# Sync-engine load and store ordering in a raw-semaphore graph-attention kernel, with the Sync loop re-peeled

A Trainium2 kernel in raw Bass, reviewed for correctness before it was run.

## The reference

~~~python
import numpy as np
import jax
import jax.numpy as jnp
def _softmax(x, axis=-1):
    return jax.nn.softmax(x, axis=axis)
def _gelu(x):
    return jax.nn.gelu(x, approximate=True)
def _silu(x):
    return jax.nn.silu(x)
def _sigmoid(x):
    return jax.nn.sigmoid(x)
def _layernorm(x, axis=-1, eps=1e-5):
    m = jnp.mean(x, axis=axis, keepdims=True)
    v = jnp.var(x, axis=axis, keepdims=True)
    return (x - m) / jnp.sqrt(v + eps)
def _scatter_add(tgt, idx, src, axis=0):
    return tgt.at[idx].add(src)
def _segment_sum(src, seg, n):
    return jax.ops.segment_sum(src, seg, n)
kernel_name = 'mk_adj_seq_d1_adj_512_ac7c18'
def setup_inputs(seed: int = 0):
    np.random.seed(seed)
    _w = jnp.asarray
    def _rec_inputs():
        import jax
        import jax.numpy as jnp
        _gk = jax.random.key(seed)
        x = 7.22e-05 + 1 * jax.random.normal(jax.random.fold_in(_gk, 1), (32, 512, 512), jnp.float32)
        _w = (1.0 + jnp.arange(512, dtype=jnp.float32)) ** -0.5
        _w = _w / _w.mean()
        _pij = jnp.clip(0.0078125 * _w[:, None] * _w[None, :], 0.0, 1.0)
        _a = jax.random.uniform(jax.random.fold_in(_gk, 2), (32, 512, 512)) < _pij
        adj = _a.astype(jnp.int32)
        return x, adj
    x, adj = _rec_inputs()
    def _L0_gnn_setup():
        import jax, jax.numpy as jnp
        import numpy as np
        import math
        D = 512
        B, L = (8, 2048)
        EPS = 1e-05
        def layer_norm(y, gamma, beta):
            mu = jnp.mean(y, axis=-1, keepdims=True)
            var = jnp.mean(jnp.square(y - mu), axis=-1, keepdims=True)
            return (y - mu) * jax.lax.rsqrt(var + EPS) * gamma + beta
        key = jax.random.key(seed)
        ks = jax.random.split(key, 8)
        s = 1.0 / math.sqrt(D)
        x = jax.random.normal(ks[0], (B, L, D), dtype=jnp.float32)
        adj = jax.random.randint(ks[1], (B, L, L), 0, 2, dtype=jnp.int32)
        Wq = jax.random.normal(ks[2], (D, D), dtype=jnp.float32) * s
        Wk = jax.random.normal(ks[3], (D, D), dtype=jnp.float32) * s
        Wv = jax.random.normal(ks[4], (D, D), dtype=jnp.float32) * s
        Wo = jax.random.normal(ks[5], (D, D), dtype=jnp.float32) * s
        bo = jnp.zeros((D,), dtype=jnp.float32)
        gamma = jnp.ones((D,), dtype=jnp.float32)
        beta = jnp.zeros((D,), dtype=jnp.float32)
        return {'x': x, 'adj': adj, 'Wq': Wq, 'Wk': Wk, 'Wv': Wv, 'Wo': Wo, 'bo': bo, 'gamma': gamma, 'beta': beta}
    _L0_gnn_all = _L0_gnn_setup()
    _L0_gnn_in = {k: v for k, v in _L0_gnn_all.items() if k in ('Wq', 'Wk', 'Wv', 'Wo', 'bo', 'gamma', 'beta', )}
    del _L0_gnn_all
    return {
        "x": x,
        "adj": adj,
        "L0_gnn_Wq": _L0_gnn_in["Wq"],
        "L0_gnn_Wk": _L0_gnn_in["Wk"],
        "L0_gnn_Wv": _L0_gnn_in["Wv"],
        "L0_gnn_Wo": _L0_gnn_in["Wo"],
        "L0_gnn_bo": _L0_gnn_in["bo"],
        "L0_gnn_gamma": _L0_gnn_in["gamma"],
        "L0_gnn_beta": _L0_gnn_in["beta"],
    }
def reference(x, adj, L0_gnn_Wq, L0_gnn_Wk, L0_gnn_Wv, L0_gnn_Wo, L0_gnn_bo, L0_gnn_gamma, L0_gnn_beta):
    import jax
    import jax.numpy as jnp
    def _L0_gnn_ref(x, adj, Wq, Wk, Wv, Wo, bo, gamma, beta):
        import jax, jax.numpy as jnp
        import numpy as np
        import math
        D = 512
        B, L = (8, 2048)
        EPS = 1e-05
        def layer_norm(y, gamma, beta):
            mu = jnp.mean(y, axis=-1, keepdims=True)
            var = jnp.mean(jnp.square(y - mu), axis=-1, keepdims=True)
            return (y - mu) * jax.lax.rsqrt(var + EPS) * gamma + beta
        d_out = Wq.shape[1]
        scale = 1.0 / math.sqrt(d_out)
        Q = x @ Wq
        K = x @ Wk
        V = x @ Wv
        sc = jnp.einsum('bld,bmd->blm', Q, K) * scale
        mask = adj == 0
        sc = jnp.where(mask, -jnp.inf, sc)
        all_inf = jnp.all(mask, axis=-1, keepdims=True)
        sc = jnp.where(all_inf, 0.0, sc)
        w = jax.nn.softmax(sc, axis=-1)
        out = jnp.einsum('blm,bmd->bld', w, V)
        y = x + out @ Wo + bo
        return layer_norm(y, gamma, beta)
    x = _L0_gnn_ref(x, adj, L0_gnn_Wq, L0_gnn_Wk, L0_gnn_Wv, L0_gnn_Wo, L0_gnn_bo, L0_gnn_gamma, L0_gnn_beta)
    return x
_drawn_inputs = setup_inputs
def setup_inputs(seed=0):
    import zlib
    import numpy as np
    out = dict(_drawn_inputs(seed))
    spreads = {'L0_gnn_bo': (0.0, 0.1), 'L0_gnn_gamma': (1.0, 0.2), 'L0_gnn_beta': (0.0, 0.1)}
    factors = {}
    for name, (base, spread) in spreads.items():
        noise = np.random.default_rng([zlib.crc32(name.encode()), seed]).standard_normal(out[name].shape)
        drawn = base * np.exp(spread * noise) if base else spread * noise
        out[name] = jnp.asarray(drawn.astype(out[name].dtype))
    for name, factor in factors.items():
        out[name] = (out[name] * factor).astype(out[name].dtype)
    return out
~~~

## The kernel before

This version failed with a semaphore race:

~~~text
SemaphoreRace: SP (I-67) increments semaphore 107:x_loaded from 16 to 32 and is not ordered after Pool (I-2132)'s wait for it >= 16, which can be met by SP (I-64) (incremented it to 16) and also by this update: on hardware the wait may pass after either.
~~~

~~~python
from contextlib import ExitStack
import concourse.bass as bass
from concourse import mybir
F32 = mybir.dt.float32
F32R = mybir.dt.float32r
I32 = mybir.dt.int32
ALU = mybir.AluOpType
ACT = mybir.ActivationFunctionType
P = 128
EPS = 1e-5
MASKED = -(2.0 ** 126)
def graph_attention(nc, xT, x, adj, wqT, wkT, wvT, wo, bo, gamma, beta, out):
    B, L, D = x.shape
    C = D // P
    R = L // P
    assert L == D and C == R and B % 2 == 0
    SCALE = float(D) ** -0.5
    STEPS = R
    x_rows = x.rearrange("b (i p) d -> b p i d", p=P)
    adj_rows = adj.rearrange("b (i p) m -> b p i m", p=P)
    out_rows = out.rearrange("b (i p) d -> b p i d", p=P)
    with ExitStack() as ctx:
        def sb(name, shape, dt=F32):
            return ctx.enter_context(nc.sbuf_tensor(name, shape, dt))
        def sem(name):
            return ctx.enter_context(nc.semaphore(name))
        def split_pair(name):
            return sb(name + "_hi", [P, C, D], F32R), sb(name + "_lo", [P, C, D], F32R)
        m_qk = split_pair("m_qk")
        m_vo = split_pair("m_vo")
        x_t = [split_pair(f"x_t{k}") for k in range(2)]
        q_t = split_pair("q_t")
        v = [split_pair(f"v{k}") for k in range(2)]
        p_t = split_pair("p_t")
        x_t_raw = sb("x_t_raw", [P, C, L])
        adj_raw = sb("adj_raw", [P, R, L], I32)
        mask_add = sb("mask_add", [P, R, L])
        probs = sb("probs", [P, R, L])
        resid = [sb(f"resid{k}", [P, R, D]) for k in range(2)]
        y = [sb(f"y{k}", [P, R, D]) for k in range(2)]
        gamma_bc = sb("gamma_bc", [P, D])
        beta_bc = sb("beta_bc", [P, D])
        bo_bc = sb("bo_bc", [P, D])
        ident = sb("ident", [P, P])
        neg_max = sb("neg_max", [P, 2, R])
        row_sum = sb("row_sum", [P, 2, R])
        row_inv = sb("row_inv", [P, 2, R])
        stats = sb("stats", [P, 2, R, 6])
        mean_var = sb("mean_var", [P, 2, R, 2])
        var_eps = sb("var_eps", [P, 2, R])
        rstd = sb("rstd", [P, 2, R])
        neg_mean_rstd = sb("neg_mean_rstd", [P, 2, R])
        neg_mean = sb("neg_mean", [P, 2, R])
        minus_half = sb("minus_half", [P, R])
        minus_one = sb("minus_one", [P, R])
        eps = sb("eps", [P, R])
        wait_slot = sb("wait_slot", [P, 1])
        banks = [ctx.enter_context(nc.psum_tensor(f"bank{k}", [P, 512], F32)) for k in range(8)]
        w_loaded = [sem(f"w_loaded{k}") for k in range(4)]
        ln_loaded = sem("ln_loaded")
        xt_loaded = sem("xt_loaded")
        adj_loaded = sem("adj_loaded")
        x_loaded = sem("x_loaded")
        w_hi = sem("w_hi")
        w_lo = sem("w_lo")
        m_ps = sem("m_ps")
        m_hi = sem("m_hi")
        m_lo = sem("m_lo")
        xt_hi = sem("xt_hi")
        xt_lo = sem("xt_lo")
        q_ps = sem("q_ps")
        q_hi = sem("q_hi")
        q_lo = sem("q_lo")
        v_ps = sem("v_ps")
        v_hi = sem("v_hi")
        v_lo = sem("v_lo")
        s_ps = sem("s_ps")
        mask_ready = sem("mask_ready")
        masked = sem("masked")
        exp_done = sem("exp_done")
        pt_ps = sem("pt_ps")
        pt_hi = sem("pt_hi")
        pt_lo = sem("pt_lo")
        o_ps = sem("o_ps")
        inv_ready = sem("inv_ready")
        resid_ready = sem("resid_ready")
        y_ready = sem("y_ready")
        stats_ready = sem("stats_ready")
        moments_ready = sem("moments_ready")
        rstd_step = sem("rstd_step")
        z_ready = sem("z_ready")
        scaled = sem("scaled")
        out_ready = sem("out_ready")
        stored = sem("stored")
        ident_zero = sem("ident_zero")
        ident_ready = sem("ident_ready")
        const_ready = sem("const_ready")
        w_raw = [resid[0], resid[1], y[0], y[1]]
        w_src = [wqT, wkT, wvT, wo]
        w_part = [v[0], v[1], p_t, q_t]
        def half_of(group):
            return banks[4 * (group % 2):4 * (group % 2) + 4]
        block = ctx.enter_context(nc.Block())
        @block.sync
        def _(sp):
            def load_xt(b):
                sp.dma_start(x_t_raw[:], xT[b]).then_inc(xt_loaded, 16)
            def load_adj(b):
                sp.dma_start(adj_raw[:], adj_rows[b]).then_inc(adj_loaded, 16)
            def load_x(b, par):
                sp.dma_start(resid[par][:], x_rows[b]).then_inc(x_loaded, 16)
            def store(b, par):
                sp.wait_ge(out_ready, STEPS * b + STEPS)
                sp.dma_start(out_rows[b], y[par][:]).then_inc(stored, 16)
            def graph(b, par, ahead=2, behind=True):
                if ahead >= 1:
                    sp.wait_ge(mask_ready, b + 1)
                    load_adj(b + 1)
                    if behind:
                        sp.wait_ge(y_ready, STEPS * b)
                    load_x(b + 1, 1 - par)
                if ahead >= 2:
                    sp.wait_ge(xt_lo, STEPS * b + 2 * STEPS)
                    load_xt(b + 2)
                if behind:
                    store(b - 1, 1 - par)
            for k in range(4):
                sp.dma_start(w_raw[k][:], w_src[k].rearrange("(c p) n -> p c n", p=P)).then_inc(w_loaded[k], 16)
                if k == 1:
                    load_xt(0)
            for row, tile in ((gamma, gamma_bc), (beta, beta_bc), (bo, bo_bc)):
                sp.dma_start(tile[:], row.rearrange("(a d) -> a d", a=1).broadcast_to([P, D])).then_inc(ln_loaded, 16)
            load_adj(0)
            sp.wait_ge(xt_lo, STEPS)
            load_xt(1)
            sp.wait_ge(w_lo, 4)
            load_x(0, 0)
            graph(0, 0, behind=False)
            with sp.Fori(1, B - 3, 2) as b:
                graph(b, 1)
                graph(b + 1, 0)
            graph(B - 3, 1)
            graph(B - 2, 0, ahead=1)
            graph(B - 1, 1, ahead=0)
            store(B - 1, 1)
            sp.wait_ge(stored, 16 * B)
        @block.tensor
        def _(pe):
            def product(bank, a, a_cols, b, signal):
                (a_hi, a_lo), (b_hi, b_lo) = a, b
                for c in range(C):
                    pe.matmul(bank[:], a_hi[:, c, a_cols], b_hi[:, c, :], start=(c == 0), stop=False)
                    pe.matmul(bank[:], a_hi[:, c, a_cols], b_lo[:, c, :], start=False, stop=False)
                    last = pe.matmul(bank[:], a_lo[:, c, a_cols], b_hi[:, c, :], start=False, stop=(c == C - 1))
                last.then_inc(signal, 1)
            def cols(k):
                return slice(P * k, P * k + P)
            def scores(b, par, first):
                pe.wait_ge(q_lo, STEPS * b + STEPS)
                if not first:
                    pe.wait_ge(v_lo, STEPS * b + STEPS)
                for i in range(R):
                    product(half_of(par)[i], q_t, cols(i), x_t[par], s_ps)
            def queries(b, par, first=False):
                pe.wait_ge(xt_lo, STEPS * b + STEPS)
                if first:
                    pe.wait_ge(v_lo, STEPS)
                else:
                    pe.wait_ge(y_ready, STEPS * b - STEPS)
                for e in range(C):
                    product(half_of(par)[e], m_qk, cols(e), x_t[par], q_ps)
            def transposes(b, par):
                for i in range(R):
                    pe.wait_ge(exp_done, STEPS * b + i + 1)
                    for j in range(R):
                        last = pe.transpose(half_of(par)[i][:, cols(j)], probs[:, i, cols(j)], ident[:])
                    last.then_inc(pt_ps, 1)
            def values(b, par, half):
                for m in range(R):
                    if half == par:
                        pe.wait_ge(q_lo, STEPS * b + m + 1)
                    product(half_of(half)[m], x_t[par], cols(m), m_vo, v_ps)
            def attend(b, par):
                p_hi, p_lo = p_t
                v_hi_part, v_lo_part = v[par]
                for i in range(R):
                    pe.wait_ge(pt_lo, STEPS * b + i + 1)
                    bank = half_of(par)[i]
                    for j in range(R):
                        at = slice(P * j, P * j + P)
                        pe.matmul(bank[:], p_hi[:, i, at], v_hi_part[:, j, :], start=(j == 0), stop=False)
                        pe.matmul(bank[:], p_hi[:, i, at], v_lo_part[:, j, :], start=False, stop=False)
                        last = pe.matmul(bank[:], p_lo[:, i, at], v_hi_part[:, j, :], start=False, stop=(j == R - 1))
                    last.then_inc(o_ps, 1)
            pe.wait_ge(w_lo, 2)
            for d in range(C):
                product(half_of(0)[d], w_part[0], cols(d), w_part[1], m_ps)
            pe.wait_ge(w_lo, 4)
            for d in range(C):
                product(half_of(1)[d], w_part[2], cols(d), w_part[3], m_ps)
            pe.wait_ge(m_lo, C)
            pe.wait_ge(xt_lo, STEPS)
            for e in range(C):
                product(half_of(0)[e], m_qk, cols(e), x_t[0], q_ps)
            pe.wait_ge(m_lo, 2 * C)
            values(0, 0, 1)
            def graph(b, par, first=False, last=False):
                scores(b, par, first)
                if not last:
                    queries(b + 1, 1 - par, first=first)
                if first:
                    pe.wait_ge(ident_ready, 1)
                transposes(b, par)
                if not last:
                    values(b + 1, 1 - par, 1 - par)
                attend(b, par)
            graph(0, 0, first=True)
            with pe.Fori(1, B - 1, 2) as b:
                graph(b, 1)
                graph(b + 1, 0)
            graph(B - 1, 1, last=True)
        @block.scalar
        def _(act):
            def high(dst, src, signal):
                act.activation(dst, src, ACT.Copy).then_inc(signal, 1)
            def split_xt(b, par):
                act.wait_ge(xt_loaded, 16 * b + 16)
                for c in range(C):
                    high(x_t[par][0][:, c, :], x_t_raw[:, c, :], xt_hi)
            def exponentials(b, par, first=False):
                if not first:
                    act.wait_ge(pt_ps, STEPS * b)
                for i in range(R):
                    act.wait_ge(masked, STEPS * b + i + 1)
                    act.activation(probs[:, i, :], half_of(par)[i][:], ACT.Exp, bias=neg_max[:, par, i:i + 1],
                                   scale=-1.0, accum_out=row_sum[:, par, i:i + 1]).then_inc(exp_done, 1)
            def normalise(b, par):
                act.wait_ge(rstd_step, 4 * b + 4)
                for i in range(R):
                    act.activation(y[par][:, i, :], y[par][:, i, :], ACT.Identity,
                                   bias=neg_mean_rstd[:, par, i:i + 1], scale=rstd[:, par, i:i + 1]).then_inc(z_ready, 1)
            def high_q(b, par):
                for e in range(C):
                    act.wait_ge(q_ps, STEPS * b + e + 1)
                    high(q_t[0][:, e, :], half_of(par)[e][:], q_hi)
            def high_v(b, par, half):
                for m in range(R):
                    act.wait_ge(v_ps, STEPS * b + m + 1)
                    high(v[par][0][:, m, :], half_of(half)[m][:], v_hi)
            def high_pt(b, par):
                for i in range(R):
                    act.wait_ge(pt_ps, STEPS * b + i + 1)
                    high(p_t[0][:, i, :], half_of(par)[i][:], pt_hi)
            for k in range(2):
                act.wait_ge(w_loaded[k], 16)
                high(w_part[k][0][:], w_raw[k][:], w_hi)
            split_xt(0, 0)
            for k in range(2, 4):
                act.wait_ge(w_loaded[k], 16)
                high(w_part[k][0][:], w_raw[k][:], w_hi)
            for k, m in enumerate((m_qk, m_vo)):
                for d in range(C):
                    act.wait_ge(m_ps, C * k + d + 1)
                    high(m[0][:, d, :], half_of(k)[d][:], m_hi)
            high_q(0, 0)
            high_v(0, 0, 1)
            split_xt(1, 1)
            def graph(b, par, ahead=2, behind=True):
                exponentials(b, par, first=not behind)
                if behind:
                    normalise(b - 1, 1 - par)
                if ahead >= 1:
                    high_q(b + 1, 1 - par)
                if ahead >= 2:
                    act.wait_ge(s_ps, STEPS * b + STEPS)
                    split_xt(b + 2, par)
                high_pt(b, par)
                if ahead >= 1:
                    high_v(b + 1, 1 - par, 1 - par)
            graph(0, 0, behind=False)
            with act.Fori(1, B - 3, 2) as b:
                graph(b, 1)
                graph(b + 1, 0)
            graph(B - 3, 1)
            graph(B - 2, 0, ahead=1)
            graph(B - 1, 1, ahead=0)
            normalise(B - 1, 1)
        @block.vector
        def _(dve):
            def low(dst, src, high_part, signal):
                dve.tensor_tensor(dst, src, high_part.bitcast(F32), ALU.subtract).then_inc(signal, 1)
            def split_xt(b, par):
                for c in range(C):
                    dve.wait_ge(xt_hi, STEPS * b + c + 1)
                    low(x_t[par][1][:, c, :], x_t_raw[:, c, :], x_t[par][0][:, c, :], xt_lo)
            def additive_mask(b):
                dve.wait_ge(adj_loaded, 16 * b + 16)
                dve.tensor_scalar(mask_add[:], adj_raw[:], 0.0, MASKED, ALU.is_equal, ALU.mult).then_inc(mask_ready, 1)
            def hold_wait():
                dve.memset(wait_slot[:], 0.0)
            def mask_scores(b, par, i):
                if i == 0:
                    dve.wait_ge(mask_ready, b + 1)
                dve.wait_ge(s_ps, STEPS * b + i + 1)
                hold_wait()
                bank = half_of(par)[i]
                dve.tensor_tensor_reduce(bank[:], bank[:], mask_add[:, i, :], -SCALE, 3.0e38, ALU.add, ALU.min,
                                         neg_max[:, par, i:i + 1]).then_inc(masked, 1)
            def moments(b, par, i):
                dve.wait_ge(y_ready, STEPS * b + i + 1)
                dve.bn_stats(stats[:, par, i, :], y[par][:, i, :]).then_inc(stats_ready, 1)
                dve.wait_ge(stats_ready, STEPS * b + i + 1)
                hold_wait()
                dve.bn_aggr(mean_var[:, par, i, :], stats[:, par, i, :]).then_inc(moments_ready, 1)
            def low_q(b, par):
                for e in range(C):
                    dve.wait_ge(q_hi, STEPS * b + e + 1)
                    low(q_t[1][:, e, :], half_of(par)[e][:], q_t[0][:, e, :], q_lo)
            def low_v(b, par, half):
                for m in range(R):
                    dve.wait_ge(v_hi, STEPS * b + m + 1)
                    low(v[par][1][:, m, :], half_of(half)[m][:], v[par][0][:, m, :], v_lo)
            def low_pt(b, par):
                for i in range(R):
                    dve.wait_ge(pt_hi, STEPS * b + i + 1)
                    low(p_t[1][:, i, :], half_of(par)[i][:], p_t[0][:, i, :], pt_lo)
            def outputs(b, par, reuse):
                dve.wait_ge(exp_done, STEPS * b + STEPS)
                dve.reciprocal(row_inv[:, par, :], row_sum[:, par, :]).then_inc(inv_ready, 1)
                dve.wait_ge(inv_ready, b + 1)
                dve.wait_ge(resid_ready, STEPS * b + STEPS)
                if reuse:
                    dve.wait_ge(stored, 16 * b - 16)
                for i in range(R):
                    dve.wait_ge(o_ps, STEPS * b + i + 1)
                    dve.scalar_tensor_tensor(y[par][:, i, :], half_of(par)[i][:], row_inv[:, par, i:i + 1],
                                             resid[par][:, i, :], ALU.mult, ALU.add).then_inc(y_ready, 1)
            for k in range(2):
                dve.wait_ge(w_hi, k + 1)
                low(w_part[k][1][:], w_raw[k][:], w_part[k][0][:], w_lo)
            split_xt(0, 0)
            for k in range(2, 4):
                dve.wait_ge(w_hi, k + 1)
                low(w_part[k][1][:], w_raw[k][:], w_part[k][0][:], w_lo)
            for k, m in enumerate((m_qk, m_vo)):
                for d in range(C):
                    dve.wait_ge(m_hi, C * k + d + 1)
                    low(m[1][:, d, :], half_of(k)[d][:], m[0][:, d, :], m_lo)
            additive_mask(0)
            low_q(0, 0)
            low_v(0, 0, 1)
            split_xt(1, 1)
            def graph(b, par, ahead=2, behind=True, reuse=True):
                for i in range(R):
                    mask_scores(b, par, i)
                    if behind:
                        moments(b - 1, 1 - par, i)
                if ahead >= 1:
                    low_q(b + 1, 1 - par)
                    additive_mask(b + 1)
                if ahead >= 2:
                    split_xt(b + 2, par)
                low_pt(b, par)
                if ahead >= 1:
                    low_v(b + 1, 1 - par, 1 - par)
                outputs(b, par, reuse)
            graph(0, 0, behind=False, reuse=False)
            graph(1, 1, reuse=False)
            with dve.Fori(2, B - 2, 2) as b:
                graph(b, 0)
                graph(b + 1, 1)
            graph(B - 2, 0, ahead=1)
            graph(B - 1, 1, ahead=0)
            for i in range(R):
                moments(B - 1, 1, i)
        @block.gpsimd
        def _(pool):
            pool.memset(minus_half[:], -0.5).then_inc(const_ready, 1)
            pool.memset(minus_one[:], -1.0).then_inc(const_ready, 1)
            pool.memset(eps[:], EPS).then_inc(const_ready, 1)
            pool.memset(ident[:], 0.0).then_inc(ident_zero, 1)
            pool.wait_ge(ident_zero, 1)
            pool.affine_select(out=ident[:], in_=ident[:], compare_op=ALU.not_equal, fill=1.0, base=0,
                               pattern=[[-1, P]], channel_multiplier=1).then_inc(ident_ready, 1)
            pool.wait_ge(const_ready, 3)
            pool.wait_ge(ln_loaded, 48)
            def residual(b, par):
                pool.wait_ge(x_loaded, 16 * b + 16)
                for i in range(R):
                    pool.tensor_tensor(resid[par][:, i, :], resid[par][:, i, :], bo_bc[:], ALU.add).then_inc(resid_ready, 1)
            def deviation(b, par):
                pool.wait_ge(moments_ready, STEPS * b + STEPS)
                pool.tensor_tensor(var_eps[:, par, :], mean_var[:, par, :, 1], eps[:], ALU.add).then_inc(rstd_step, 1)
                pool.wait_ge(rstd_step, 4 * b + 1)
                pool.tensor_tensor(rstd[:, par, :], var_eps[:, par, :], minus_half[:], ALU.pow).then_inc(rstd_step, 1)
                pool.tensor_tensor(neg_mean[:, par, :], mean_var[:, par, :, 0], minus_one[:], ALU.mult).then_inc(rstd_step, 1)
                pool.wait_ge(rstd_step, 4 * b + 3)
                pool.tensor_tensor(neg_mean_rstd[:, par, :], neg_mean[:, par, :], rstd[:, par, :], ALU.mult).then_inc(rstd_step, 1)
            def affine(b, par):
                for i in range(R):
                    pool.wait_ge(z_ready, STEPS * b + i + 1)
                    pool.tensor_tensor(y[par][:, i, :], y[par][:, i, :], gamma_bc[:], ALU.mult).then_inc(scaled, 1)
                for i in range(R):
                    pool.wait_ge(scaled, STEPS * b + i + 1)
                    pool.tensor_tensor(y[par][:, i, :], y[par][:, i, :], beta_bc[:], ALU.add).then_inc(out_ready, 1)
            residual(0, 0)
            with pool.Fori(0, B - 2, 2) as b:
                residual(b + 1, 1)
                deviation(b, 0)
                affine(b, 0)
                residual(b + 2, 0)
                deviation(b + 1, 1)
                affine(b + 1, 1)
            residual(B - 1, 1)
            deviation(B - 2, 0)
            affine(B - 2, 0)
            deviation(B - 1, 1)
            affine(B - 1, 1)
def kernel(x, adj, L0_gnn_Wq, L0_gnn_Wk, L0_gnn_Wv, L0_gnn_Wo, L0_gnn_bo, L0_gnn_gamma, L0_gnn_beta):
    import numpy as np
    import concourse.bacc as bacc
    from concourse.bass_utils import run_bass_kernel_spmd
    x = np.asarray(x)
    B, L, D = x.shape
    arrays = {
        "xT": np.ascontiguousarray(x.transpose(0, 2, 1).reshape(B, D // P, P, L).transpose(0, 2, 1, 3)),
        "x": np.ascontiguousarray(x),
        "adj": np.ascontiguousarray(np.asarray(adj)),
        "wqT": np.ascontiguousarray(np.asarray(L0_gnn_Wq).T),
        "wkT": np.ascontiguousarray(np.asarray(L0_gnn_Wk).T),
        "wvT": np.ascontiguousarray(np.asarray(L0_gnn_Wv).T),
        "wo": np.ascontiguousarray(np.asarray(L0_gnn_Wo)),
        "bo": np.ascontiguousarray(np.asarray(L0_gnn_bo)),
        "gamma": np.ascontiguousarray(np.asarray(L0_gnn_gamma)),
        "beta": np.ascontiguousarray(np.asarray(L0_gnn_beta)),
    }
    nc = bacc.Bacc("TRN2", target_bir_lowering=False, num_devices=1)
    args = [nc.dram_tensor(f"in_{n}", a.shape, mybir.dt.from_np(a.dtype), kind="ExternalInput").ap() for n, a in arrays.items()]
    out = nc.dram_tensor("out_y", x.shape, F32, kind="ExternalOutput").ap()
    graph_attention(nc, *args, out)
    r = run_bass_kernel_spmd(nc, [{f"in_{n}": a for n, a in arrays.items()}], core_ids=[0])
    return r.results[0]["out_y"]
~~~

## The change

The kernel computes masked graph attention with residual and layer norm for 32 graphs, software-pipelined over five engines with hand-written semaphores. This version makes each residual load wait until the Pool engine has finished the previous graph's residual, so only one `x_loaded` transfer can count towards a Pool wait. Each output store waits for the previous store to land, so `stored` rises in a fixed order. The Sync program peels graph 1, whose store has no predecessor, and graph B-4, so the remaining graphs pair up in the loop.

~~~diff
--- before.py
+++ after.py
@@ -108,23 +108,26 @@
             def load_adj(b):
                 sp.dma_start(adj_raw[:], adj_rows[b]).then_inc(adj_loaded, 16)
             def load_x(b, par):
                 sp.dma_start(resid[par][:], x_rows[b]).then_inc(x_loaded, 16)
-            def store(b, par):
+            def store(b, par, first=False):
+                if not first:
+                    sp.wait_ge(stored, 16 * b)
                 sp.wait_ge(out_ready, STEPS * b + STEPS)
                 sp.dma_start(out_rows[b], y[par][:]).then_inc(stored, 16)
-            def graph(b, par, ahead=2, behind=True):
+            def graph(b, par, ahead=2, behind=True, second=False):
                 if ahead >= 1:
                     sp.wait_ge(mask_ready, b + 1)
                     load_adj(b + 1)
+                    sp.wait_ge(resid_ready, STEPS * b + STEPS)
                     if behind:
                         sp.wait_ge(y_ready, STEPS * b)
                     load_x(b + 1, 1 - par)
                 if ahead >= 2:
                     sp.wait_ge(xt_lo, STEPS * b + 2 * STEPS)
                     load_xt(b + 2)
                 if behind:
-                    store(b - 1, 1 - par)
+                    store(b - 1, 1 - par, first=second)
             for k in range(4):
                 sp.dma_start(w_raw[k][:], w_src[k].rearrange("(c p) n -> p c n", p=P)).then_inc(w_loaded[k], 16)
                 if k == 1:
                     load_xt(0)
@@ -135,11 +138,13 @@
             load_xt(1)
             sp.wait_ge(w_lo, 4)
             load_x(0, 0)
             graph(0, 0, behind=False)
-            with sp.Fori(1, B - 3, 2) as b:
-                graph(b, 1)
-                graph(b + 1, 0)
+            graph(1, 1, second=True)
+            with sp.Fori(2, B - 4, 2) as b:
+                graph(b, 0)
+                graph(b + 1, 1)
+            graph(B - 4, 0)
             graph(B - 3, 1)
             graph(B - 2, 0, ahead=1)
             graph(B - 1, 1, ahead=0)
             store(B - 1, 1)
~~~

## The check

The check is the build for the chip, then a run in the instruction-level simulator with its race detector on. The run must end, and the outputs must be finite and agree with the reference within bounds. The ways it can end:

A. it passes
B. a data race: two accesses to the same memory (SBUF, PSUM or DRAM) that nothing orders, a PSUM bank conflict among them
C. a semaphore race: a wait that different increments can meet, or an increment or clear that is not ordered with a wait and can change what the wait sees
D. deadlock or hang: instructions wait on each other for ever, whether the build finds the cycle, the simulator stops, or the run times out
E. NaN or inf turns up in an output or on the way
F. wrong values: finite, but they differ from the reference by more than the check allows
G. a read of memory that was never written or still holds another tile's data, or an access out of bounds
H. the build refuses the kernel: no space, an operand or instruction that the hardware rules do not allow, or a check of the builder such as low-precision accumulation
I. the chip stops the program with an error

## The review, before the run

The numbers used are B=32, R=C=STEPS=4.

**`x_loaded`.** Pool waits for `16 * b + 16` in `residual(b)` and then raises `resid_ready`. SP now runs `sp.wait_ge(resid_ready, STEPS * b + STEPS)` before `load_x(b + 1, 1 - par)`. The next increment is therefore ordered after Pool's wait, which closes the reported race. The tile itself is free through `y_ready >= 4b`, or through `w_lo >= 4` for graph 0.

**`stored`, the place deserving least trust.** DVE `outputs(b)` waits `16 * b - 16`, which is met by store b-2. Store b-1 is not ordered after that DVE wait, because DVE may reach it late. SP now waits `stored >= 16*(b-1)` before issuing store b-1, so store b-2 has landed before any further increment begins. The threshold can only first be met by store b-2. This is the same producer-ordered pattern as `w_hi`, where ACT's second increment is not ordered after DVE's first wait. Those increments came before the earlier report and were not flagged. The remaining doubt is whether the detector credits this ordering for DMA increments.

**Other DMA semaphores.**
- `load_xt(b+2)` follows `xt_lo >= 4b+8`, hence ACT's wait for transfer b+1.
- `load_adj(b+1)` follows `mask_ready >= b+1`, hence DVE's `adj_loaded` wait.
- `ln_loaded` is waited on only at its total of 48.
- Each weight has its own semaphore.

**Sync trip counts.** The sequence is graph 0, graph 1, the loop b=2..26 by 2 (graphs 2..27), then 28, 29, 30, 31. Parities match. The last `load_xt` is 31 at graph 29 and the last `load_x` is 31 at graph 30. There are 32 stores, and the final wait is 512.

**Deadlock from the new waits.** `resid_ready` for b needs Pool past `affine(b-2)`. That needs ACT `normalise(b-2)` in its graph b-1, and DVE moments in graph b-1. Their loads were issued by SP in graph b-1 or earlier. `residual(b)` uses `load_x(b)` from SP graph b-1. At b=0, `load_x(0, 0)` precedes the wait. The `stored` wait needs only the previous DMA to complete. No cycle was found.

**PSUM halves.**
- `queries(b+1)` waits `y_ready >= 4b`, so `outputs(b-1)` has read that half.
- `values` waits `q_lo` per bank, and `scores` waits `v_lo`.
- `transposes` waits `exp_done` per bank, and `attend` waits `pt_lo` per bank.
- In the hi and lo splits ACT reads a bank before DVE does, through the `*_hi` semaphores, so there the two are never in the same bank together.

**Reused SBUF.**
- `x_t[par]` is rewritten after `s_ps >= 4b+4`.
- `probs` is rewritten after `pt_ps >= 4b`.
- `q_t`, `p_t` and `v` are rewritten only after a later PE product (for `p_t`, a later PE transpose) has signalled. PE completes in order, so the earlier readers are done.
- `y[par]` is rewritten after store b-2.
- `mean_var` and `rstd` are protected by the same chain through `out_ready` and `z_ready`.
- `row_sum` and `neg_max` are protected by `masked` and `exp_done`.
- The weight staging in `resid` and `y` is released by `w_lo`.

**Same-engine dependences.** `stats_ready`, `inv_ready`, `mask_ready`, `rstd_step`, `scaled`, `const_ready` and `ident_zero` each carry an explicit wait. The Trainium skill's GPSIMD reference says consecutive Pool instructions are no barrier between cores. Pool's dependent steps here wait on semaphores anyway.

**Layouts and numerics.** `m_qk` is Wq·Wkᵀ and `m_vo` is Wv·Wo, so the scores and the projected output match the reference algebraically. Masked entries become about +3.8e36 after scaling, and exp gives 0. A fully masked row has every entry equal to `neg_max`, so it gives exp(0)=1 and uniform weights, as in the reference. Splitting into hi and lo F32R parts drops only the lo·lo term. The variance is the population one, with eps added before the power.

**Space and unwritten reads.** SBUF use is about 199 KiB per partition and unchanged; this layout already built. Every tile that is read is written first.

Chances: A 74, B 5, C 12, D 2, E 1, F 3, G 1, H 1, I 1.

Forecast: A

## The result

The version failed with a data race.

~~~text
RaceCondition: Single-core race (core 0)
WRITE(wait_slot) without proper synchronization with prior op WRITE(wait_slot) which is DVE instruction #30, but this WRITE is only synchronized with DVE instructions through #21.
Prior Instruction I-1634 : DVE Memset wait:S[s_ps]>=1 out=[dt.float32@wait_slot_set:[[1, 128], [1, 1]]] mode=Const constant=0 
Current Instruction I-1637 : DVE Memset wait:S[s_ps]>=2 out=[dt.float32@wait_slot_set:[[1, 128], [1, 1]]] mode=Const constant=0 
~~~

## The repair

A later version passed the same check. Against the failing version:

~~~diff
--- before.py
+++ after.py
@@ -54,7 +54,7 @@
         minus_half = sb("minus_half", [P, R])
         minus_one = sb("minus_one", [P, R])
         eps = sb("eps", [P, R])
-        wait_slot = sb("wait_slot", [P, 1])
+        wait_slot = sb("wait_slot", [P, 2, R, 2])
         banks = [ctx.enter_context(nc.psum_tensor(f"bank{k}", [P, 512], F32)) for k in range(8)]
         w_loaded = [sem(f"w_loaded{k}") for k in range(4)]
         ln_loaded = sem("ln_loaded")
@@ -301,13 +301,13 @@
             def additive_mask(b):
                 dve.wait_ge(adj_loaded, 16 * b + 16)
                 dve.tensor_scalar(mask_add[:], adj_raw[:], 0.0, MASKED, ALU.is_equal, ALU.mult).then_inc(mask_ready, 1)
-            def hold_wait():
-                dve.memset(wait_slot[:], 0.0)
+            def hold_wait(par, i, use):
+                dve.memset(wait_slot[:, par, i, use:use + 1], 0.0)
             def mask_scores(b, par, i):
                 if i == 0:
                     dve.wait_ge(mask_ready, b + 1)
                 dve.wait_ge(s_ps, STEPS * b + i + 1)
-                hold_wait()
+                hold_wait(par, i, 0)
                 bank = half_of(par)[i]
                 dve.tensor_tensor_reduce(bank[:], bank[:], mask_add[:, i, :], -SCALE, 3.0e38, ALU.add, ALU.min,
                                          neg_max[:, par, i:i + 1]).then_inc(masked, 1)
@@ -315,7 +315,7 @@
                 dve.wait_ge(y_ready, STEPS * b + i + 1)
                 dve.bn_stats(stats[:, par, i, :], y[par][:, i, :]).then_inc(stats_ready, 1)
                 dve.wait_ge(stats_ready, STEPS * b + i + 1)
-                hold_wait()
+                hold_wait(par, i, 1)
                 dve.bn_aggr(mean_var[:, par, i, :], stats[:, par, i, :]).then_inc(moments_ready, 1)
             def low_q(b, par):
                 for e in range(C):
~~~

## Which parts matter

Each of these was run through the same check:

- only the part of the repair at lines 57 to 57 (from `wait_slot = sb("wait_slot", [P, 1])`) of the failing version: failed with a data race, as before
- the repair without its part at lines 57 to 57 (from `wait_slot = sb("wait_slot", [P, 1])`) of the failing version: was refused by the build ("IndexError: too many indices for AP: access pattern is 2-dimensional, but 4 were indexed /   line 372, in _: graph(0, 0, behind=False, reuse=False) /   line 360, in graph: mask_scores(b, par, i)")

## Why

**The fault.** `wait_slot = sb("wait_slot", [P, 1])` is one cell per partition. `hold_wait()` writes all of it with `dve.memset(wait_slot[:], 0.0)`, and it is called from every `mask_scores` and every `moments`. Between some of these writes DVE waits on nothing that shows the earlier one has finished. In the tool text each reported memset also carries the `s_ps` wait.

**The arithmetic of the message.** Count DVE instructions from the start of its program:

- #1–#2: `low` for weights 0 and 1
- #3–#6: `split_xt(0, 0)`
- #7–#8: `low` for weights 2 and 3
- #9–#16: the `m_lo` splits, 2 × 4
- #17: `additive_mask(0)`
- #18–#21: `low_q(0, 0)`
- #22–#25: `low_v(0, 0, 1)`
- #26–#29: `split_xt(1, 1)`
- #30: the memset of `mask_scores(0, 0, 0)`
- #31: its `tensor_tensor_reduce`
- #32: the memset of `mask_scores(0, 0, 1)`

Graph 0 runs with `behind=False`, so no `moments` stands between #30 and #32.

The only wait in between is `dve.wait_ge(s_ps, STEPS * b + i + 1)`, here `s_ps >= 2`. PE raises `s_ps` in `scores`, after `pe.wait_ge(q_lo, STEPS * b + STEPS)`. With `first=True` it skips the `v_lo` wait. `q_lo >= 4` is met by #21. Through PE, DVE therefore knows its own progress only through #21, the tool's number, and #30 is uncovered. `masked`, raised by #31, is never waited on by DVE.

By the code, later graphs have the same gap. The memset in `moments(b - 1, 1 - par, i)` is followed by the one in `mask_scores(b, par, i + 1)`, and only `s_ps` stands between. The run stopped at the first case.

**The repair.** The tile becomes `[P, 2, R, 2]`, and `hold_wait(par, i, use)` writes one cell chosen by parity, row block and caller. A cell comes round again two graphs later.

- **`use` 0:** `outputs` waits `exp_done >= 4b + 4`. That follows ACT's `masked` waits, which follow the reduces issued after those memsets.
- **`use` 1:** the `stats_ready` wait just before the memset covers every earlier DVE instruction.

This takes away the unordered overlap itself, so it is more than silencing. It adds no ordering and changes no value, since no instruction reads `wait_slot`.

**Which lines count.** The new shape alone failed as before, because `wait_slot[:]` still covers the whole tile. The other lines without the shape were refused with the IndexError. The shape and the indexed memset are needed together.

The Sync-engine edits have nothing to do with this fault. The `hold_wait` code is the same in the version before the change, and the passing version keeps the Sync edits. So the `resid_ready` wait, the `stored` wait and the re-peeled loop are accepted by the check.

**Not settled.** Why the earlier version reported `x_loaded` first is not shown. A plausible account is that its `load_x(1, 1)` needed only `mask_ready >= 1`, which is DVE #17, well before #32. A DVE wait on `masked` before the next memset should also order the reported pair; in later graphs the memset in `moments` comes after the `masked` increment, so there a wait on `moments_ready` would be needed (neither run).

## On a chip

Only the checker objects, as far as the code shows: every write to `wait_slot` stores the same 0.0 and no instruction reads it, so any order of landing leaves the outputs unchanged. The Trainium skill's VectorE page (DVE Perf Modes) does measure stale same-engine reads between two consecutive instructions without a semaphore (one intervening DVE instruction, as #31 is here, removed them), so a missing wait on a tile that is read could do harm. No chip run is shown.

## The review in hindsight

The review never names `wait_slot`. Its section "Reused SBUF" goes through `x_t`, `probs`, `q_t`, `y`, `mean_var` and others, but leaves out the SBUF tile that is rewritten most often on a single engine.

The step that went wrong is "Same-engine dependences. `stats_ready`, `inv_ready`, `mask_ready`, `rstd_step`, `scaled`, `const_ready` and `ident_zero` each carry an explicit wait." It lists the waits that exist and does not look for same-engine pairs that have none. The scratch tile that nobody reads was not considered, although two writes of the same bytes are also a pair.

Listing the callers of `hold_wait()` would have shown it. From `mask_scores(0, 0, 0)` to `mask_scores(0, 0, 1)` the only wait is on `s_ps`, and `masked` has no waiter on DVE. Following `s_ps` back through `scores` ends at `q_lo`, before the first memset.

Its reading of `stored` and of `x_loaded` is borne out by the passing version, which keeps those lines; its remaining doubt, whether the detector credits the `stored` ordering, is answered there in favour of the code. The forecast was A, with 5 on B.

## What to carry to other kernels

In a kernel with hand-written semaphores, list every writer of every tile, including dummies that nothing reads, and look for an explicit drain, or a wait that depends on the first write's completion, between each two writes of the same bytes on the same engine (PE's accumulating matmuls have none here, and the passing version keeps them so). A wait on another engine covers only the part of its own program that the other engine had waited for, so follow the chain back and count. After a repair clears one report, check the unchanged code again: the first report can hide faults that were already there.
